# Self-attention: a third slot for the stacked keys and queries, loaded one step further ahead, and the denominators' reciprocal cut into quarters between the maxima

A Trainium2 kernel in raw Bass, reviewed for correctness before it was run.

## The reference

~~~python
import numpy as np
import jax
import jax.numpy as jnp
def _softmax(x, axis=-1):
    return jax.nn.softmax(x, axis=axis)
def _gelu(x):
    return jax.nn.gelu(x, approximate=True)
def _silu(x):
    return jax.nn.silu(x)
def _sigmoid(x):
    return jax.nn.sigmoid(x)
def _layernorm(x, axis=-1, eps=1e-05):
    m = jnp.mean(x, axis=axis, keepdims=True)
    v = jnp.var(x, axis=axis, keepdims=True)
    return (x - m) / jnp.sqrt(v + eps)
def _scatter_add(tgt, idx, src, axis=0):
    return tgt.at[idx].add(src)
def _segment_sum(src, seg, n):
    return jax.ops.segment_sum(src, seg, n)
kernel_name = 'mk_perceiver_d1_seqx_r2_1553c7'
def setup_inputs(seed: int=0):
    np.random.seed(seed)
    _w = jnp.asarray
    def _rec_inputs():
        import jax
        import jax.numpy as jnp
        _rk = jax.random.key(seed)
        x = -0.0002928 + 1 * jax.random.normal(jax.random.fold_in(_rk, 1), (2, 512, 512), jnp.float32)
        _lenS = 512 - jax.random.randint(jax.random.fold_in(_rk, 7), (2,), 0, max(1, 512 // 4) + 1, jnp.int32)
        _lenS2 = 8192 - jax.random.randint(jax.random.fold_in(_rk, 8), (2,), 0, max(1, 8192 // 4) + 1, jnp.int32)
        _ctx_1024P = jax.random.normal(jax.random.fold_in(_rk, 11), (2, 16, 512), jnp.float32)
        _ctx_1024c = jax.random.dirichlet(jax.random.fold_in(_rk, 511), 0.3 * jnp.ones((16,), jnp.float32), (2, 8192))
        _ctx_1024t = jnp.einsum('bsk,bkd->bsd', _ctx_1024c, _ctx_1024P)
        _ctx_1024t = _ctx_1024t * jax.lax.rsqrt(jnp.mean(jnp.square(_ctx_1024t)) + 1e-12) * 0.953939
        ctx_1024 = 4.13588e-05 + 0.999923 * (_ctx_1024t + 0.3 * jax.random.normal(jax.random.fold_in(_rk, 611), (2, 8192, 512), jnp.float32))
        return (x, ctx_1024)
    x, ctx_1024 = _rec_inputs()
    def _L0_xattn_setup():
        import jax, jax.numpy as jnp
        import numpy as np
        EMBED_DIM = 512
        NUM_HEADS = 16
        HEAD_DIM = EMBED_DIM // NUM_HEADS
        key = jax.random.key(seed)
        ks = jax.random.split(key, 11)
        B, Q, K = (4, 512, 1024)
        s = 1.0 / np.sqrt(EMBED_DIM)
        return {'query': jax.random.normal(ks[0], (B, Q, EMBED_DIM), jnp.float32), 'key': jax.random.normal(ks[1], (B, K, EMBED_DIM), jnp.float32), 'value': jax.random.normal(ks[2], (B, K, EMBED_DIM), jnp.float32), 'Wq': jax.random.normal(ks[3], (EMBED_DIM, EMBED_DIM), jnp.float32) * s, 'bq': jnp.zeros((EMBED_DIM,), jnp.float32), 'Wk': jax.random.normal(ks[4], (EMBED_DIM, EMBED_DIM), jnp.float32) * s, 'bk': jnp.zeros((EMBED_DIM,), jnp.float32), 'Wv': jax.random.normal(ks[5], (EMBED_DIM, EMBED_DIM), jnp.float32) * s, 'bv': jnp.zeros((EMBED_DIM,), jnp.float32), 'Wo': jax.random.normal(ks[6], (EMBED_DIM, EMBED_DIM), jnp.float32) * s, 'bo': jnp.zeros((EMBED_DIM,), jnp.float32)}
    _L0_xattn_all = _L0_xattn_setup()
    _L0_xattn_in = {k: v for k, v in _L0_xattn_all.items() if k in ('Wq', 'bq', 'Wk', 'bk', 'Wv', 'bv', 'Wo', 'bo')}
    del _L0_xattn_all
    def _L0_attn_setup():
        import jax, jax.numpy as jnp
        import numpy as np
        SEQLEN, K, OLDK, HEADS = (1024, 512, 512, 16)
        BASE = 10000.0
        def rope(x):
            t = x.shape[1]
            half = K // 2
            theta = 1.0 / BASE ** (jnp.arange(half, dtype=jnp.float32) / half)
            ang = jnp.arange(t, dtype=jnp.float32)[:, None] * theta[None, :]
            cos, sin = (jnp.cos(ang), jnp.sin(ang))
            xr = x.reshape(x.shape[0], t, half, 2)
            xe, xo = (xr[..., 0], xr[..., 1])
            re = xe * cos - xo * sin
            im = xe * sin + xo * cos
            return jnp.stack([re, im], axis=-1).reshape(x.shape)
        key = jax.random.key(seed)
        ks = jax.random.split(key, 5)
        b = 4
        x = jax.random.normal(ks[0], (b, SEQLEN, OLDK), jnp.float32)
        sc_in = 1.0 / np.sqrt(OLDK).astype(np.float32)
        Wq = jax.random.normal(ks[1], (K, OLDK), jnp.float32) * sc_in
        Wk = jax.random.normal(ks[2], (K, OLDK), jnp.float32) * sc_in
        Wv = jax.random.normal(ks[3], (K, OLDK), jnp.float32) * sc_in
        Wu = jax.random.normal(ks[4], (K, K), jnp.float32) * (1.0 / np.sqrt(K).astype(np.float32))
        bu = jnp.zeros((K,), jnp.float32)
        return {'x': x, 'Wq': Wq, 'Wk': Wk, 'Wv': Wv, 'Wu': Wu, 'bu': bu}
    _L0_attn_all = _L0_attn_setup()
    _L0_attn_in = {k: v for k, v in _L0_attn_all.items() if k in ('Wq', 'Wk', 'Wv', 'Wu', 'bu')}
    del _L0_attn_all
    def _L0_ffn_setup():
        import jax, jax.numpy as jnp
        import numpy as np
        B, S, H, E = (4, 1024, 512, 8)
        key = jax.random.key(seed)
        k1, k2, k3 = jax.random.split(key, 3)
        scale_w = 1.0 / np.sqrt(H)
        return {'x': jax.random.normal(k1, (B, S, H), dtype=jnp.float32), 'router_w': jax.random.normal(k2, (H, E), dtype=jnp.float32) * scale_w, 'router_b': jnp.zeros((E,), dtype=jnp.float32), 'expert_w': jax.random.normal(k3, (E, H, H), dtype=jnp.float32) * scale_w, 'expert_b': jnp.zeros((E, H), dtype=jnp.float32)}
    _L0_ffn_all = _L0_ffn_setup()
    _L0_ffn_in = {k: v for k, v in _L0_ffn_all.items() if k in ('router_w', 'router_b', 'expert_w', 'expert_b')}
    del _L0_ffn_all
    return {'x': x, 'ctx_1024': ctx_1024, 'L0_xattn_Wq': _L0_xattn_in['Wq'], 'L0_xattn_bq': _L0_xattn_in['bq'], 'L0_xattn_Wk': _L0_xattn_in['Wk'], 'L0_xattn_bk': _L0_xattn_in['bk'], 'L0_xattn_Wv': _L0_xattn_in['Wv'], 'L0_xattn_bv': _L0_xattn_in['bv'], 'L0_xattn_Wo': _L0_xattn_in['Wo'], 'L0_xattn_bo': _L0_xattn_in['bo'], 'L0_attn_Wq': _L0_attn_in['Wq'], 'L0_attn_Wk': _L0_attn_in['Wk'], 'L0_attn_Wv': _L0_attn_in['Wv'], 'L0_attn_Wu': _L0_attn_in['Wu'], 'L0_attn_bu': _L0_attn_in['bu'], 'L0_ffn_router_w': _L0_ffn_in['router_w'], 'L0_ffn_router_b': _L0_ffn_in['router_b'], 'L0_ffn_expert_w': _L0_ffn_in['expert_w'], 'L0_ffn_expert_b': _L0_ffn_in['expert_b']}
def reference(x, ctx_1024, L0_xattn_Wq, L0_xattn_bq, L0_xattn_Wk, L0_xattn_bk, L0_xattn_Wv, L0_xattn_bv, L0_xattn_Wo, L0_xattn_bo, L0_attn_Wq, L0_attn_Wk, L0_attn_Wv, L0_attn_Wu, L0_attn_bu, L0_ffn_router_w, L0_ffn_router_b, L0_ffn_expert_w, L0_ffn_expert_b):
    import jax
    import jax.numpy as jnp
    def _L0_xattn_ref(query, key, value, Wq, bq, Wk, bk, Wv, bv, Wo, bo):
        import jax, jax.numpy as jnp
        import numpy as np
        EMBED_DIM = 512
        NUM_HEADS = 16
        HEAD_DIM = EMBED_DIM // NUM_HEADS
        B = query.shape[0]
        q = query @ Wq.T + bq
        k = key @ Wk.T + bk
        v = value @ Wv.T + bv
        q = q.reshape(B, -1, NUM_HEADS, HEAD_DIM)
        k = k.reshape(B, -1, NUM_HEADS, HEAD_DIM)
        v = v.reshape(B, -1, NUM_HEADS, HEAD_DIM)
        scores = jnp.einsum('bqhd,bkhd->bhqk', q, k) / np.sqrt(HEAD_DIM).astype(np.float32)
        probs = jax.nn.softmax(scores, axis=-1)
        out = jnp.einsum('bhqk,bkhd->bqhd', probs, v)
        out = out.reshape(B, -1, EMBED_DIM)
        return out @ Wo.T + bo
    def _L0_attn_ref(x, Wq, Wk, Wv, Wu, bu):
        import jax, jax.numpy as jnp
        import numpy as np
        SEQLEN, K, OLDK, HEADS = (1024, 512, 512, 16)
        BASE = 10000.0
        def rope(x):
            t = x.shape[1]
            half = K // 2
            theta = 1.0 / BASE ** (jnp.arange(half, dtype=jnp.float32) / half)
            ang = jnp.arange(t, dtype=jnp.float32)[:, None] * theta[None, :]
            cos, sin = (jnp.cos(ang), jnp.sin(ang))
            xr = x.reshape(x.shape[0], t, half, 2)
            xe, xo = (xr[..., 0], xr[..., 1])
            re = xe * cos - xo * sin
            im = xe * sin + xo * cos
            return jnp.stack([re, im], axis=-1).reshape(x.shape)
        b, t, _ = x.shape
        h = HEADS
        s = K // h
        q = rope(x @ Wq.T)
        k = rope(x @ Wk.T)
        v = x @ Wv.T
        q = q.reshape(b, t, h, s).transpose(0, 2, 1, 3)
        k = k.reshape(b, t, h, s).transpose(0, 2, 1, 3)
        v = v.reshape(b, t, h, s).transpose(0, 2, 1, 3)
        dot = jnp.einsum('bhqd,bhkd->bhqk', q, k) / jnp.sqrt(jnp.float32(s))
        att = jax.nn.softmax(dot, axis=-1)
        out = jnp.einsum('bhqk,bhkd->bhqd', att, v)
        out = out.transpose(0, 2, 1, 3).reshape(b, t, h * s)
        return out @ Wu.T + bu
    def _L0_ffn_ref(x, router_w, router_b, expert_w, expert_b):
        import jax, jax.numpy as jnp
        import numpy as np
        B, S, H, E = (4, 1024, 512, 8)
        b, s, h = x.shape
        xt = x.reshape(b * s, h)
        logits = xt @ router_w + router_b
        probs = jax.nn.softmax(logits, axis=-1)
        gate = jnp.max(probs, axis=-1)
        idx = jnp.argmax(probs, axis=-1)
        out_all = jnp.einsum('th,ehd->ted', xt, expert_w) + expert_b[None, :, :]
        e_out = jnp.take_along_axis(out_all, idx[:, None, None], axis=1)[:, 0, :]
        y = gate[:, None] * e_out
        return y.reshape(b, s, h)
    x = x + _L0_xattn_ref(_layernorm(x, axis=-1), ctx_1024, ctx_1024, L0_xattn_Wq, L0_xattn_bq, L0_xattn_Wk, L0_xattn_bk, L0_xattn_Wv, L0_xattn_bv, L0_xattn_Wo, L0_xattn_bo)
    x = x + _L0_attn_ref(_layernorm(x, axis=-1), L0_attn_Wq, L0_attn_Wk, L0_attn_Wv, L0_attn_Wu, L0_attn_bu)
    x = x + _L0_ffn_ref(_layernorm(x, axis=-1), L0_ffn_router_w, L0_ffn_router_b, L0_ffn_expert_w, L0_ffn_expert_b)
    return x
_drawn_inputs = setup_inputs
def setup_inputs(seed=0):
    import zlib
    import numpy as np
    out = dict(_drawn_inputs(seed))
    spreads = {'L0_xattn_bq': (0.0, 0.1),
     'L0_xattn_bk': (0.0, 0.8),
     'L0_xattn_bv': (0.0, 0.1),
     'L0_xattn_bo': (0.0, 0.1),
     'L0_attn_bu': (0.0, 0.1),
     'L0_ffn_router_b': (0.0, 0.1),
     'L0_ffn_expert_b': (0.0, 0.287)}
    factors = {}
    for name, (base, spread) in spreads.items():
        noise = np.random.default_rng([zlib.crc32(name.encode()), seed]).standard_normal(out[name].shape)
        drawn = base * np.exp(spread * noise) if base else spread * noise
        out[name] = jnp.asarray(drawn.astype(out[name].dtype))
    for name, factor in factors.items():
        out[name] = (out[name] * factor).astype(out[name].dtype)
    return out
~~~

## The kernel before

This version passed the check below.

Parts that the change does not touch are left out, as marked.

~~~python
from contextlib import ExitStack
import concourse.bass as bass
from concourse import mybir
F32 = mybir.dt.float32
F32R = mybir.dt.float32r
ALU = mybir.AluOpType
ACT = mybir.ActivationFunctionType
AX_X = mybir.AxisListType.X
P = 128
B = 2
T = 512
D = 512
DT = D // P
H = 16
HD = D // H
HG = P // HD
G = H // HG
KC = 512
KT = KC // P
TT = T // P
SCALE = float(HD) ** -0.5
EPS = 1e-5
STACK = 3 * HD
NT = B * TT
E = 8
ROWS = STACK + HG
BIG = 1e30
def fp(ap):
    return ap.bitcast(F32)
class Norm:
    def __init__(self, nc, ctx, tag, x, ident):
        sb = lambda name, shape, dt=F32: ctx.enter_context(nc.sbuf_tensor(f"{tag}_{name}", shape, dt))
        sem = lambda name: ctx.enter_context(nc.semaphore(f"{tag}_{name}"))
        self.x, self.ident = x, ident
        self.ps = ctx.enter_context(nc.psum_tensor(f"{tag}_ps_turn", [P, 2, 512], F32))
# ... lines 36 to 52 left out
    def vector_4_apply(self, dve):
        y, w, step = self.rstd, self.work, self.vector_steps
        dve.wait_ge(self.std_done, 1)
        dve.reciprocal(y[:], self.std[:]).then_inc(step, 1)
        dve.wait_ge(step, 2 * NT + 2)
        dve.tensor_tensor(w[:], y[:], y[:], ALU.mult).then_inc(step, 1)
# ... lines 59 to 80 left out
    def scalar_6_hi(self, act):
        for k in range(B * DT):
            act.wait_ge(self.turned, k + 1)
            act.activation(self.hi[:, k % DT, self._tokens(k)], self.ps[:, k % 2, :], ACT.Copy).then_inc(self.hi_done, 1)
    def vector_7_lo(self, dve):
        for k in range(B * DT):
# ... lines 87 to 95 left out
def project_queries(nc, x, wq, bq, ident, q_split):
    with ExitStack() as ctx:
        sb = lambda name, shape, dt=F32: ctx.enter_context(nc.sbuf_tensor(name, shape, dt))
        sem = lambda name: ctx.enter_context(nc.semaphore(name))
        ps_q = ctx.enter_context(nc.psum_tensor("a_ps_q", [P, 2, 512], F32))
# ... lines 101 to 111 left out
        def _(sp):
# ... lines 113 to 117 left out
            for m in range(B * G):
                sp.wait_ge(qh_done, m + 1)
                sp.dma_start(q_split[m // G, 0, m % G], fp(qh[:, m % 2, :])).then_inc(q_stored[m % 2], 16)
                sp.wait_ge(ql_done, m + 1)
                sp.dma_start(q_split[m // G, 1, m % G], fp(ql[:, m % 2, :])).then_inc(q_stored[m % 2], 16)
            for stored in q_stored:
                sp.wait_ge(stored, 16 * B * G)
        @block.scalar
        def _(act):
            act.wait_ge(w_in, 16)
            act.activation(wh[:], w[:], ACT.Copy).then_inc(wh_done, 1)
            norm.scalar_3_root(act)
            norm.scalar_6_hi(act)
# ... lines 131 to 138 left out
        def _(dve):
# ... lines 140 to 143 left out
            dve.wait_ge(wh_done, 1)
            dve.tensor_tensor(wl[:], w[:], fp(wh[:]), ALU.subtract).then_inc(wl_done, 1)
            norm.vector_4_apply(dve)
            norm.vector_7_lo(dve)
            for m in range(B * G):
                dve.wait_ge(qh_done, m + 1)
                dve.scalar_tensor_tensor(ql[:, m % 2, :], ps_q[:, m % 2, :], bias[:, m % G:m % G + 1],
                                         fp(qh[:, m % 2, :]), ALU.add, ALU.subtract).then_inc(ql_done, 1)
        @block.tensor
        def _(pe):
# ... lines 154 to 156 left out
            for m in range(B * G):
# ... lines 158 to 161 left out
                exact_product(pe, ps_q[:, m % 2, :], lambda part, d: (wh, wl)[part][:, d, g * P:(g + 1) * P],
                              lambda part, d: (norm.hi, norm.lo)[part][:, d, b * T:(b + 1) * T]).then_inc(q_mm, 1)
def cross_attention(nc, ctx_t, wk, bk, wv, bv, ident, onehot, q_split, attended, CH):
    STEPS = CH * G
    NCH = B * CH
    with ExitStack() as ctx:
        sb = lambda name, shape, dt=F32: ctx.enter_context(nc.sbuf_tensor(name, shape, dt))
        sem = lambda name: ctx.enter_context(nc.semaphore(name))
        bank = lambda name, n=1: ctx.enter_context(nc.psum_tensor(name, [P, n, 512], F32))
# ... lines 171 to 212 left out
        def _(sp):
# ... lines 214 to 217 left out
            sp.dma_start(prob[:, 1], wv).then_inc(c_in, 16)
            sp.dma_start(psum4[STACK:P], onehot).then_inc(c_in, 16)
            sp.dma_start(raw[:], ctx_t[0]).then_inc(raw_in, 16)
            sp.wait_ge(ctx_lo, DT)
            sp.dma_start(raw[:], ctx_t[1]).then_inc(raw_in, 16)
            def stack_k(k, slot, par, free=None):
# ... lines 224 to 226 left out
                for j in range(HG):
                    rows = slice(HD * j, HD * (j + 1))
                    for q in range(2):
                        sp.dma_start(fp(kst[HD * q:HD * (q + 1), slot, j, :]), fp(knh[rows, par, :])).then_inc(kst_in[par], 16)
                sp.wait_ge(k_lo, k + 1)
                for j in range(HG):
                    rows = slice(HD * j, HD * (j + 1))
                    sp.dma_start(fp(kst[2 * HD:STACK, slot, j, :]), fp(knl[rows, par, :])).then_inc(kst_in[par], 16)
            stack_k(0, 0, 0)
            stack_k(1, 1, 1)
            stack_k(2, 2, 0)
            with sp.Fori(0, B) as b:
                for g in range(G):
                    for q, part in enumerate((0, 1, 0)):
                        src = q_split[bass.ds(b, 1), part, g].rearrange("o (j r) t -> r (o j) t", j=HG)
                        sp.dma_start(fp(qst[HD * q:HD * (q + 1), g]), src).then_inc(qst_in, 16)
                with sp.Fori(0, CH // 2) as c2:
                    for u in range(2):
                        for g in range(G):
                            C = b * CH + c2 * 2 + u
                            N = C * G + g
# ... lines 248 to 259 left out
        def _(act):
            act.wait_ge(c_in, 96)
            act.activation(wkh[:], prob[:, 0], ACT.Copy).then_inc(w_split, 1)
            act.activation(wvh[:], prob[:, 1], ACT.Copy).then_inc(w_split, 1)
            act.activation(idr[:], idn[:], ACT.Copy).then_inc(w_split, 1)
            for g in range(G):
                act.activation(kst[STACK:P, g], psum4[STACK:P], ACT.Copy).then_inc(w_split, 1)
            def split_hi(C, half):
                act.wait_ge(raw_in, 16 * C + 16)
                s = slice(2 * half, 2 * half + 2)
                act.activation(chi[:, s, :], raw[:, s, :], ACT.Copy).then_inc(ctx_hi, 1)
            def k_evac(k, proj, g, par, loaded=None):
                act.wait_ge(proj_mm, proj)
# ... lines 273 to 280 left out
            def shift_copy(M, g):
                act.wait_ge(shift_mm, M + 1)
                act.activation(qst[STACK:ROWS, g, 0], ps_x[STACK:ROWS, 0, :],
                               ACT.Copy).then_inc(shift_in, 1)
            def scale_exp(M):
                act.wait_ge(drop_made, M + 1)
                act.wait_ge(scale_made, M + 1)
                act.activation(scale_t[:], drop[:].rearrange("p (t j) -> p t j", t=TT).unsqueeze(3).to_broadcast(
                    [P, TT, HG, HD]), ACT.Exp, scale=SCALE).then_inc(scale_made, 1)
            def exps(N, b, t, heads):
                for j in heads:
# ... lines 292 to 294 left out
                    act.wait_ge(score_mm, 16 * N + 4 * t + j + 1)
                    act.activation(prob[:, t, j, :], ps_s[:, j % 2, :], ACT.Exp, scale=SCALE).then_inc(exp_done, 1)
            split_hi(0, 0)
            split_hi(0, 1)
# ... lines 299 to 302 left out
            with act.Fori(0, B) as b:
                shift_copy(b * (STEPS + 1), 0)
                scale_exp(b * (STEPS + 1))
                with act.Fori(0, CH // 2) as c2:
                    for u in range(2):
                        for g in range(G):
                            C = b * CH + c2 * 2 + u
                            N = C * G + g
                            exps(N, b, 0, range(4))
                            act.wait_ge(scale_mm, N + 1)
                            act.wait_ge(scaled, N + 1)
                            act.copy(scale_b[:], ps_x[:, 0, :]).then_inc(scale_in, 1)
                            k_evac(N + 3, n_proj(N) + 1, (g + 3) % G, (g + 1) % 2, n_stacked(C, g + 1))
                            if g == 0:
# ... lines 317 to 330 left out
        def _(dve):
            dve.memset(ones[:], 1.0).then_inc(ready, 1)
            dve.memset(val[:, 1, KT - 1], 0.0).then_inc(ready, 1)
            dve.memset(fp(nmax_w[:]), 0.0).then_inc(shift_in, 1)
            dve.memset(scale_t[:], 0.0).then_inc(scale_made, 1)
            dve.memset(nmax_new[:].bitcast(F32), BIG).then_inc(shift_in_2, 1)
            dve.memset(acc_o[:], 0.0).then_inc(o_added, 1)
            dve.memset(acc_d[:], 0.0).then_inc(d_added, 1)
            dve.memset(ps_o[:], 0.0).then_inc(pv_mm, 4)
            dve.memset(fp(nmax[:]), BIG).then_inc(nmax_kept, 1)
            dve.memset(scale_b[:], 0.0).then_inc(scaled, 1)
            dve.memset(tile_max[:], 0.0).then_inc(max_read, 16)
            dve.wait_ge(w_split, 2)
            dve.tensor_tensor(wkl[:], prob[:, 0], fp(wkh[:]), ALU.subtract).then_inc(w_split, 1)
            dve.tensor_tensor(wvl[:], prob[:, 1], fp(wvh[:]), ALU.subtract).then_inc(w_split, 1)
            dve.wait_ge(w_split, 9)
            dve.memset(prob[:], 0.0).then_inc(exp_done, 16)
            dve.memset(psum4[:], 0.0).then_inc(summed, 3)
            def split_lo(C, d):
                dve.wait_ge(ctx_hi, 2 * C + 1 + d // 2)
                dve.tensor_tensor(clo[:, d, :], raw[:, d, :], fp(chi[:, d, :]), ALU.subtract).then_inc(ctx_lo, 1)
            def k_evac(k, g, par):
                dve.wait_ge(k_hi, k + 1)
                dve.scalar_tensor_tensor(knl[:, par, :], ps_p[:, 0, :], bk_s[:, g:g + 1], fp(knh[:, par, :]),
                                         ALU.add, ALU.subtract).then_inc(k_lo, 1)
            def maxima(M, first, n):
                for k in range(first, first + n):
                    j, t = k // TT, k % TT
# ... lines 359 to 361 left out
            def update_max(M, b, g):
# ... lines 363 to 366 left out
                dve.wait_ge(nmax_made, M + 1)
                dve.wait_ge(shift_in, M + 1)
                dve.tensor_copy(nmax_w[:, :, STACK:ROWS], fp(nmax_new[:]).rearrange("p (t j) -> p t j", t=TT)
                                ).then_inc(nmax_wide, 1)
                dve.wait_ge(scale_made, M + 1)
                dve.tensor_tensor(drop[:], fp(nmax_new[:]), fp(nmax[:, g, :]), ALU.subtract).then_inc(drop_made, 1)
                dve.wait_ge(drop_made, M + 1)
                dve.tensor_copy(nmax[:, g, :], fp(nmax_new[:])).then_inc(nmax_kept, 1)
            def shift_copy(M, g):
                dve.wait_ge(shift_in, M + 2)
                for j in range(1, HG):
                    dve.tensor_copy(qst[STACK:ROWS, g, j], fp(qst[STACK:ROWS, g, 0])).then_inc(shift_in_2, 1)
            def add_out(N, b, g):
                dve.wait_ge(pv_mm, n_pv(N, b, -1))
                dve.wait_ge(scaled, N + 1)
                dve.tensor_tensor(acc_o[:, g, :], ps_o[:, 0, :], acc_o[:, g, :], ALU.add).then_inc(o_added, 1)
            def add_den(N, b, g):
                dve.wait_ge(den_mm, N + b + 1)
                dve.tensor_tensor(acc_d[:, g, :], ps_d[:, 0, :], acc_d[:, g, :], ALU.add).then_inc(d_added, 1)
            for d in range(DT):
                split_lo(0, d)
# ... lines 388 to 390 left out
            with dve.Fori(0, B) as b:
                dve.wait_ge(nmax_kept, b * (STEPS + 2) + 1)
                dve.memset(fp(nmax[:]), BIG).then_inc(nmax_kept, 1)
                maxima(b * (STEPS + 1), 0, 16)
                update_max(b * (STEPS + 1), b, 0)
                shift_copy(b * (STEPS + 1), 0)
                with dve.Fori(0, CH // 2) as c2:
                    for u in range(2):
                        for g in range(G):
                            C = b * CH + c2 * 2 + u
                            N = C * G + g
                            M = N + b + 1
# ... lines 403 to 414 left out
                N = (b + 1) * STEPS
                add_out(N, b, G - 1)
                add_den(N, b, G - 1)
                dve.wait_ge(d_added, n_added(N, b))
                dve.reciprocal(acc_d[:], acc_d[:]).then_inc(inv_made, 1)
                dve.wait_ge(inv_made, b + 1)
                dve.tensor_tensor(acc_o[:], acc_o[:], acc_d[:], ALU.mult).then_inc(norm_mul, 1)
# ... lines 422 to 427 left out
        def _(pool):
            with pool.Fori(0, B) as b:
                with pool.Fori(0, STEPS // G) as c:
                    for g in range(G):
                        N = (b * CH + c) * G + g
# ... lines 433 to 446 left out
        def _(pe):
            pe.wait_ge(ready, 2)
            pe.wait_ge(w_split, 9)
            def project_k(part, g):
                wp, cp = ((wkh, chi), (wkh, clo), (wkl, chi))[part]
                for d in range(DT):
                    mm = pe.matmul(ps_p[:, 0, :], wp[:, d, g * P:(g + 1) * P], cp[:, d, :],
                                   start=(part == 0 and d == 0), stop=(part == 2 and d == DT - 1))
                if part == 2:
                    mm.then_inc(proj_mm, 1)
            def project_v(part, t):
                cp, wp = ((chi, wvh), (chi, wvl), (clo, wvh))[part]
                for d in range(DT):
# ... lines 460 to 490 left out
            def scale_rows(N, b):
                pe.wait_ge(scale_made, N + b + 2)
                pe.wait_ge(shift_in, N + b + 2)
                for t in range(TT):
                    mm = pe.transpose(ps_x[:, 0, t * P:(t + 1) * P], scale_t[:, t].rearrange("p j r -> p (j r)"), idn[:])
# ... lines 496 to 509 left out
            with pe.Fori(0, B) as b:
# ... lines 511 to 513 left out
                for k in range(16):
                    max_scores(M0, 0, k)
                pe.wait_ge(shift_in, M0 + 1)
                shift_rows(M0)
                pe.wait_ge(o_added, b * (STEPS + 1) + 1)
# ... lines 519 to 523 left out
                with pe.Fori(0, CH // 2) as c2:
                    for u in range(2):
                        for g in range(G):
                            C = b * CH + c2 * 2 + u
                            N = C * G + g
                            M = N + b + 1
# ... lines 530 to 535 left out
                            peak(1)
                            pe.wait_ge(shift_in, N + b + 2)
                            score(0, 0)
                            pe.wait_ge(shift_in_2, 3 * (N + b) + 2)
# ... lines 540 to 589 left out
                N = (b + 1) * STEPS
                values(N - 1, 1, G - 1, 3)
                denominators(N, b)
class Merge:
    def __init__(self, nc, ctx, tag):
        sb = lambda name, shape, dt=F32: ctx.enter_context(nc.sbuf_tensor(f"{tag}_{name}", shape, dt))
        sem = lambda name: ctx.enter_context(nc.semaphore(f"{tag}_{name}"))
        self.ps = ctx.enter_context(nc.psum_tensor(f"{tag}_ps_merge", [P, 2, 512], F32))
# ... lines 598 to 610 left out
    def scalar_2_hi(self, act):
        act.wait_ge(self.w_in, 16)
        act.activation(self.wh[:], self.w[:], ACT.Copy).then_inc(self.wh_done, 1)
        for b in range(B):
            act.wait_ge(self.o_in[b], 16)
            act.activation(self.oh[:, b], self.o[:, b], ACT.Copy).then_inc(self.oh_done, 1)
    def gpsimd_2_bias(self, pool):
        pool.wait_ge(self.bias_in, 16)
# ... lines 619 to 622 left out
    def vector_3_lo(self, dve):
        dve.wait_ge(self.wh_done, 1)
        dve.tensor_tensor(self.wl[:], self.w[:], fp(self.wh[:]), ALU.subtract).then_inc(self.wl_done, 1)
        for b in range(B):
            dve.wait_ge(self.oh_done, b + 1)
            dve.tensor_tensor(self.ol[:, b], self.o[:, b], fp(self.oh[:, b]), ALU.subtract).then_inc(self.ol_done, 1)
    def tensor_4_product(self, pe):
        pe.wait_ge(self.wl_done, 1)
        for i in range(NT):
# ... lines 632 to 635 left out
            exact_product(pe, self.ps[:, i % 2, :], lambda part, d: (self.oh, self.ol)[part][:, b, d, t * P:(t + 1) * P],
                          lambda part, d: (self.wh, self.wl)[part][:, d, :]).then_inc(self.mm, 1)
    def vector_5_add(self, dve, i):
        dve.wait_ge(self.mm, i + 1)
# ... lines 640 to 642 left out
def project_self(nc, x, attended, wo, bo, w_qkv, cos, sin, ident, x1, qk_split, v_out):
    with ExitStack() as ctx:
        sb = lambda name, shape, dt=F32: ctx.enter_context(nc.sbuf_tensor(name, shape, dt))
        sem = lambda name: ctx.enter_context(nc.semaphore(name))
        idn = sb("c_id", [P, P])
        merge = Merge(nc, ctx, "cm")
        ps_e = ctx.enter_context(nc.psum_tensor("c_ps_pair", [P, 2, 2, 512], F32))
# ... lines 650 to 664 left out
        PAIRS = 2 * B * 2
        @block.sync
        def _(sp):
# ... lines 668 to 680 left out
            for m in range(PAIRS):
                which, b, e = m // (2 * B), (m // 2) % B, m % 2
                for r in range(2):
                    rows = slice(r * HD // 2, (r + 1) * HD // 2)
                    for part, src, done in ((0, part_h, ph_done), (1, part_l, pl_done)):
                        sp.wait_ge(done, 2 * m + r + 1)
                        dst = qk_split[b, which, part, 2 * e:2 * e + 2, :, rows].rearrange("g j r t -> (g j) r t")
                        sp.dma_start(dst, fp(src[:, m % 2, r, :])).then_inc(parts_out[m % 2], 16)
            for i in range(NT):
                sp.wait_ge(v_done, i + 1)
# ... lines 691 to 709 left out
        def _(act):
            merge.scalar_2_hi(act)
            def weights(n):
# ... lines 713 to 715 left out
                if n == 2:
                    act.wait_ge(pair_mm, PAIRS // 2)
                act.activation(parts[n][0][:], merge.w[:], ACT.Copy).then_inc(wh_done, 1)
            weights(0)
            norm.scalar_3_root(act)
            norm.scalar_6_hi(act)
            weights(1)
            for m in range(PAIRS):
                for r in range(2):
                    act.wait_ge(turns, 2 * m + r + 1)
                    if m >= 2:
                        act.wait_ge(parts_out[m % 2], 64 * (m // 2))
                    act.activation(part_h[:, m % 2, r, :], turned_qk[:, r], ACT.Copy).then_inc(ph_done, 1)
                if m == PAIRS // 2:
                    weights(2)
# ... lines 731 to 736 left out
        def _(dve):
# ... lines 738 to 742 left out
            def weights(n):
                dve.wait_ge(wh_done, n + 1)
                high, low = parts[n]
                dve.tensor_tensor(low[:], merge.w[:], fp(high[:]), ALU.subtract).then_inc(wl_done, 1)
            weights(0)
            norm.vector_4_apply(dve)
            norm.vector_7_lo(dve)
            weights(1)
            dve.wait_ge(c_in, 48)
            for m in range(PAIRS):
                e = m % 2
                dve.wait_ge(pair_mm, m + 1)
                if m:
                    dve.wait_ge(turns, 2 * m)
                for n, (half, tab) in enumerate(((0, 0), (1, 1), (0, 1), (1, 0))):
                    dve.tensor_tensor(prod[:, n], ps_e[:, m % 2, half, :], table[:, tab, e, :], ALU.mult).then_inc(mults, 1)
                for r in range(2):
                    dve.wait_ge(ph_done, 2 * m + r + 1)
                    dve.tensor_tensor(part_l[:, m % 2, r, :], turned_qk[:, r], fp(part_h[:, m % 2, r, :]),
                                      ALU.subtract).then_inc(pl_done, 1)
                if m == PAIRS // 2:
                    weights(2)
        @block.tensor
        def _(pe):
            pe.wait_ge(c_in, 48)
            merge.tensor_4_product(pe)
            norm.tensor_5_turn(pe)
            for m in range(PAIRS):
                b, e = (m // 2) % B, m % 2
                pe.wait_ge(wl_done, 1 + m // (2 * B))
                pe.wait_ge(norm.lo_done, DT * (b + 1))
                if m >= 2:
                    pe.wait_ge(mults, 4 * (m - 1))
                for half in range(2):
                    c = (2 * half + e) * P
                    mm = exact_product(pe, ps_e[:, m % 2, half, :], lambda part, d: parts[m // (2 * B)][part][:, d, c:c + P],
                                       lambda part, d: (norm.hi, norm.lo)[part][:, d, b * T:(b + 1) * T])
                mm.then_inc(pair_mm, 1)
            pe.wait_ge(wl_done, 3)
            for i in range(NT):
                if i < 2:
                    pe.wait_ge(mults, 4 * (PAIRS - 1))
                else:
                    pe.wait_ge(v_done, i - 1)
                exact_product(pe, ps_e[:, 0, i % 2, :], lambda part, d: (norm.hi, norm.lo)[part][:, d, i * P:(i + 1) * P],
                              lambda part, d: parts[2][part][:, d, :]).then_inc(v_mm, 1)
def self_attention(nc, qk_split, v_in, ident, onehot, attended):
    STEPS = B * G
    with ExitStack() as ctx:
        sb = lambda name, shape, dt=F32: ctx.enter_context(nc.sbuf_tensor(name, shape, dt))
        sem = lambda name: ctx.enter_context(nc.semaphore(name))
        bank = lambda name, n=1: ctx.enter_context(nc.psum_tensor(name, [P, n, 512], F32))
        ps_s, ps_m, ps_o, ps_d, ps_x = (bank("d_ps_score", 2), bank("d_ps_max", 2), bank("d_ps_out", 2),
                                        bank("d_ps_den"), bank("d_ps_turn"))
        idn, idr, ones = sb("d_idn", [P, P]), sb("d_idr", [P, P], F32R), sb("d_ones", [P, HD])
        hot = sb("d_hot", [P, HG, T])
        kst, qst = sb("d_kst", [P, 2, HG, T], F32R), sb("d_qst", [P, 2, HG, T], F32R)
        val = sb("d_val", [P, B, TT, D])
        prob, pair = sb("d_prob", [P, TT, HG, T]), sb("d_pair", [P, 2, HG, T])
        tile_max, nmax_w = sb("d_tile_max", [P, TT, HG]), sb("d_nmax_w", [P, TT, P], F32R)
        inv, out = sb("d_inv", [P, T]), sb("d_out", [P, 2, T])
        c_in, v_in_sem, zeroed, consts = sem("d_c_in"), sem("d_v_in"), sem("d_zeroed"), sem("d_consts")
        stack_in = [sem("d_stack_in0"), sem("d_stack_in1")]
        max_mm, max_read, wide = sem("d_max_mm"), sem("d_max_read"), sem("d_wide")
        shift_mm, shift_in = sem("d_shift_mm"), sem("d_shift_in")
        score_mm, exp_done, pv_mm, summed, den_mm = (sem("d_score_mm"), sem("d_exp_done"), sem("d_pv_mm"),
                                                     sem("d_summed"), sem("d_den_mm"))
        inv_done, out_done, out_sent = sem("d_inv_done"), sem("d_out_done"), [sem("d_out_sent0"), sem("d_out_sent1")]
        block = ctx.enter_context(nc.Block())
        @block.sync
        def _(sp):
            sp.dma_start(idn[:], ident).then_inc(c_in, 16)
            sp.dma_start(hot[STACK:P], onehot).then_inc(c_in, 16)
            def stacks(n):
                b, g = n // G, n % G
                for which, dst, order in ((1, kst, (0, 0, 1)), (0, qst, (0, 1, 0))):
                    for q, part in enumerate(order):
                        sp.dma_start(fp(dst[HD * q:HD * (q + 1), n % 2]), qk_split[b, which, part, g].rearrange(
                            "j r t -> r j t")).then_inc(stack_in[n % 2], 16)
            stacks(0)
            for b in range(B):
                sp.dma_start(val[:, b], v_in[b]).then_inc(v_in_sem, 16)
            stacks(1)
            for n in range(STEPS):
                if n + 2 < STEPS:
                    sp.wait_ge(score_mm, 16 * (n + 1))
                    stacks(n + 2)
                sp.wait_ge(out_done, n + 1)
                sp.dma_start(attended[n // G, :, n % G, :], out[:, n % 2, :]).then_inc(out_sent[n % 2], 16)
            for sent in out_sent:
                sp.wait_ge(sent, 8 * STEPS)
        @block.gpsimd
        def _(pool):
            for n in range(STEPS):
                for k in range(2):
                    pool.wait_ge(exp_done, 16 * n + 8 * k + 8)
                    if n:
                        pool.wait_ge(den_mm, n)
                    pool.tensor_tensor(pair[:, k], prob[:, 2 * k], prob[:, 2 * k + 1], ALU.add).then_inc(summed, 1)
        @block.scalar
        def _(act):
            act.wait_ge(c_in, 32)
            act.activation(idr[:], idn[:], ACT.Copy).then_inc(consts, 1)
            for s in range(2):
                act.activation(kst[STACK:P, s], hot[STACK:P], ACT.Copy).then_inc(consts, 1)
            def shift_copy(n):
                act.wait_ge(shift_mm, n + 1)
                for j in range(HG):
                    act.activation(qst[STACK:ROWS, n % 2, j], ps_x[STACK:ROWS, 0, :], ACT.Copy).then_inc(shift_in, 1)
            shift_copy(0)
            for n in range(STEPS):
                for t in range(TT):
                    for j in range(HG):
                        if t == 3 and j == 2 and n + 1 < STEPS:
                            shift_copy(n + 1)
                        if n and j == 0:
                            act.wait_ge(pv_mm, 4 * (n - 1) + t + 1)
                            act.wait_ge(summed, 2 * (n - 1) + t // 2 + 1)
                        act.wait_ge(score_mm, 16 * n + 4 * t + j + 1)
                        act.activation(prob[:, t, j, :], ps_s[:, j % 2, :], ACT.Exp, scale=SCALE).then_inc(exp_done, 1)
        @block.vector
        def _(dve):
            dve.memset(ones[:], 1.0).then_inc(zeroed, 1)
            dve.memset(fp(nmax_w[:]), 0.0).then_inc(zeroed, 1)
            def maxima(n, first, count):
                for k in range(first, first + count):
                    dve.wait_ge(max_mm, 16 * n + k + 1)
                    dve.tensor_reduce(tile_max[:, k % TT, k // TT:k // TT + 1], ps_m[:, k % 2, :], AX_X, ALU.max,
                                      negate=True).then_inc(max_read, 1)
            def shift(n):
                dve.wait_ge(max_read, 16 * n + 16)
                if n:
                    dve.wait_ge(shift_mm, n)
                else:
                    dve.wait_ge(zeroed, 2)
                dve.tensor_copy(nmax_w[:, :, STACK:ROWS], tile_max[:]).then_inc(wide, 1)
            def finish(n):
                dve.wait_ge(den_mm, n + 1)
                if n:
                    dve.wait_ge(out_done, n)
                dve.reciprocal(inv[:], ps_d[:, 0, :]).then_inc(inv_done, 1)
                dve.wait_ge(inv_done, n + 1)
                if n >= 2:
                    dve.wait_ge(out_sent[n % 2], 16 * (n // 2))
                dve.wait_ge(pv_mm, 4 * n + 4)
                dve.tensor_tensor(out[:, n % 2, :], ps_o[:, n % 2, :], inv[:], ALU.mult).then_inc(out_done, 1)
            maxima(0, 0, 16)
            shift(0)
            for n in range(STEPS):
                if n + 1 < STEPS:
                    maxima(n + 1, 0, 10)
                if n:
                    finish(n - 1)
                if n + 1 < STEPS:
                    maxima(n + 1, 10, 6)
                    shift(n + 1)
            finish(STEPS - 1)
        @block.tensor
        def _(pe):
            pe.wait_ge(zeroed, 2)
            pe.wait_ge(consts, 3)
            def max_scores(n, k):
                s, j, t = n % 2, k // TT, k % TT
                if 16 * n + k >= 2:
                    pe.wait_ge(max_read, 16 * n + k - 1)
                pe.matmul(ps_m[:, k % 2, :], qst[0:STACK, s, j, t * P:(t + 1) * P], kst[0:STACK, s, j, :],
                          start=True, stop=True).then_inc(max_mm, 1)
            def shift_rows(n):
                pe.wait_ge(wide, n + 1)
                for t in range(TT):
                    mm = pe.matmul(ps_x[:, 0, t * P:(t + 1) * P], nmax_w[:, t, :], idr[:], start=True, stop=True)
                mm.then_inc(shift_mm, 1)
            def values(n, t):
                pe.wait_ge(exp_done, 16 * n + 4 * t + 4)
                for j in range(HG):
                    c = ((n % G) * HG + j) * HD
                    mm = pe.matmul(ps_o[j * HD:(j + 1) * HD, n % 2, :], val[:, n // G, t, c:c + HD], prob[:, t, j, :],
                                   start=(t == 0), stop=(t == TT - 1))
                mm.then_inc(pv_mm, 1)
            def denominators(n):
                pe.wait_ge(summed, 2 * n + 2)
                if n:
                    pe.wait_ge(inv_done, n)
                for k in range(2):
                    for j in range(HG):
                        mm = pe.matmul(ps_d[j * HD:(j + 1) * HD, 0, :], ones[:], pair[:, k, j, :], start=(k == 0), stop=(k == 1))
                mm.then_inc(den_mm, 1)
            def scores(n, t, j):
                if 16 * n + 4 * t + j >= 2:
                    pe.wait_ge(exp_done, 16 * n + 4 * t + j - 1)
                pe.matmul(ps_s[:, j % 2, :], kst[0:ROWS, n % 2, j, t * P:(t + 1) * P], qst[0:ROWS, n % 2, j, :],
                          start=True, stop=True).then_inc(score_mm, 1)
            pe.wait_ge(stack_in[0], 96)
            for k in range(16):
                max_scores(0, k)
            shift_rows(0)
            pe.wait_ge(v_in_sem, 16 * B)
            for n in range(STEPS):
                last = n + 1 == STEPS
                peak = lambda k: None if last else max_scores(n + 1, k)
                if not last:
                    pe.wait_ge(stack_in[(n + 1) % 2], 96 * ((n + 1) // 2 + 1))
                peak(0)
                peak(1)
                if n:
                    values(n - 1, 3)
                peak(2)
                for j in range(HG):
                    pe.wait_ge(shift_in, HG * n + j + 1)
                    scores(n, 0, j)
                    if j < 3:
                        peak(3 + j)
                scores(n, 1, 0)
                peak(6)
                scores(n, 1, 1)
                peak(7)
                if n >= 2:
                    pe.wait_ge(out_done, n - 1)
                values(n, 0)
                peak(8)
                scores(n, 1, 2)
                if n:
                    denominators(n - 1)
                peak(9)
                scores(n, 1, 3)
                for j in range(HG):
                    scores(n, 2, j)
                    peak(10 + j)
                    if j == 1:
                        values(n, 1)
                peak(14)
                scores(n, 3, 0)
                peak(15)
                values(n, 2)
                scores(n, 3, 1)
                if not last:
                    shift_rows(n + 1)
                scores(n, 3, 2)
# ... lines 981 to 983 left out
def experts(nc, x1, attended, wu, bu, ident, router_w, router_b, index, expert_w, expert_b, out):
    with ExitStack() as ctx:
        sb = lambda name, shape, dt=F32: ctx.enter_context(nc.sbuf_tensor(name, shape, dt))
        sem = lambda name: ctx.enter_context(nc.semaphore(name))
        idn = sb("e_id", [P, P])
        ps_y = ctx.enter_context(nc.psum_tensor("e_ps_y", [P, 2, 512], F32))
        ps_r = ctx.enter_context(nc.psum_tensor("e_ps_router", [P, 512], F32))
        ps_c = ctx.enter_context(nc.psum_tensor("e_ps_coef", [P, 512], F32))
# ... lines 992 to 1027 left out
        def _(act):
            act.wait_ge(c_in, 80)
            act.activation(rwh[:], rw[:], ACT.Copy).then_inc(rwh_done, 1)
            merge.scalar_2_hi(act)
            norm.scalar_3_root(act)
            norm.scalar_6_hi(act)
            def weights(e, slot, free=None):
                act.wait_ge(raw_in, 16 * e + 16)
                if free is not None:
                    act.wait_ge(y_mm, free)
                act.activation(wh[:, slot], raw[:], ACT.Copy).then_inc(wh_done, 1)
            weights(0, 0)
            act.wait_ge(chain, 3)
# ... lines 1041 to 1050 left out
        def _(dve):
            dve.wait_ge(rwh_done, 1)
            dve.tensor_tensor(rwl[:], rw[:], fp(rwh[:]), ALU.subtract).then_inc(rwl_done, 1)
            merge.vector_3_lo(dve)
            for i in range(NT):
# ... lines 1056 to 1060 left out
            def weights(e, slot):
                dve.wait_ge(wh_done, e + 1)
                dve.tensor_tensor(wl[:, slot], raw[:], fp(wh[:, slot]), ALU.subtract).then_inc(wl_done, 1)
            steps = [0]
            def link(ins):
# ... lines 1066 to 1106 left out
        def _(pe):
# ... lines 1108 to 1128 left out
            def apply(e, slot, first=False):
                pe.wait_ge(wl_done, e + 1)
                for i in range(NT):
# ... lines 1132 to 1135 left out
                    exact_product(pe, ps_y[:, i % 2, :], lambda part, d: (norm.hi, norm.lo)[part][:, d, i * P:(i + 1) * P],
                                  lambda part, d: (wh, wl)[part][:, slot, d, :]).then_inc(y_mm, 1)
            apply(0, 0, True)
            apply(1, 1)
# ... lines 1140 to 1142 left out
def perceiver_block(nc, a, out):
    scratch = lambda name, shape: nc.dram_tensor(name, shape, F32, kind="Internal").ap()
# ... lines 1145 to 1155 left out
def kernel(**inputs):
# ... lines 1157 to 1173 left out
    arrays = {
# ... lines 1175 to 1183 left out
        "router_w": tiles(x["L0_ffn_router_w"]), "router_b": np.ascontiguousarray(np.tile(x["L0_ffn_router_b"], NT)).reshape(1, NT, E),
# ... lines 1185 to 1191 left out
    for name, a in arrays.items():
        feed[f"in_{name}"] = np.ascontiguousarray(a)
        ins[name] = nc.dram_tensor(f"in_{name}", a.shape, F32, kind="ExternalInput").ap()
    out = nc.dram_tensor("out", (B, T, D), F32, kind="ExternalOutput").ap()
# ... lines 1196 to 1199 left out
~~~

## The change

The change lets the loads of the stacked keys and queries run three steps ahead instead of two. `kst` and `qst` get `SLOTS = 3` slots, three stacks are loaded up front, and step n+3 is loaded as soon as the scores of step n are finished. On the Vector engine the long reciprocal of the denominators becomes four reciprocals of 128 columns, placed between single maxima of the next step, so that TensorE waits less for a free `ps_m` bank.

~~~diff
--- before.py
+++ after.py
@@ -787,17 +787,18 @@
                 exact_product(pe, ps_e[:, 0, i % 2, :], lambda part, d: (norm.hi, norm.lo)[part][:, d, i * P:(i + 1) * P],
                               lambda part, d: parts[2][part][:, d, :]).then_inc(v_mm, 1)
 def self_attention(nc, qk_split, v_in, ident, onehot, attended):
     STEPS = B * G
+    SLOTS = 3
     with ExitStack() as ctx:
         sb = lambda name, shape, dt=F32: ctx.enter_context(nc.sbuf_tensor(name, shape, dt))
         sem = lambda name: ctx.enter_context(nc.semaphore(name))
         bank = lambda name, n=1: ctx.enter_context(nc.psum_tensor(name, [P, n, 512], F32))
         ps_s, ps_m, ps_o, ps_d, ps_x = (bank("d_ps_score", 2), bank("d_ps_max", 2), bank("d_ps_out", 2),
                                         bank("d_ps_den"), bank("d_ps_turn"))
         idn, idr, ones = sb("d_idn", [P, P]), sb("d_idr", [P, P], F32R), sb("d_ones", [P, HD])
         hot = sb("d_hot", [P, HG, T])
-        kst, qst = sb("d_kst", [P, 2, HG, T], F32R), sb("d_qst", [P, 2, HG, T], F32R)
+        kst, qst = sb("d_kst", [P, SLOTS, HG, T], F32R), sb("d_qst", [P, SLOTS, HG, T], F32R)
         val = sb("d_val", [P, B, TT, D])
         prob, pair = sb("d_prob", [P, TT, HG, T]), sb("d_pair", [P, 2, HG, T])
         tile_max, nmax_w = sb("d_tile_max", [P, TT, HG]), sb("d_nmax_w", [P, TT, P], F32R)
         inv, out = sb("d_inv", [P, T]), sb("d_out", [P, 2, T])
@@ -816,18 +817,19 @@
             def stacks(n):
                 b, g = n // G, n % G
                 for which, dst, order in ((1, kst, (0, 0, 1)), (0, qst, (0, 1, 0))):
                     for q, part in enumerate(order):
-                        sp.dma_start(fp(dst[HD * q:HD * (q + 1), n % 2]), qk_split[b, which, part, g].rearrange(
+                        sp.dma_start(fp(dst[HD * q:HD * (q + 1), n % SLOTS]), qk_split[b, which, part, g].rearrange(
                             "j r t -> r j t")).then_inc(stack_in[n % 2], 16)
             stacks(0)
             for b in range(B):
                 sp.dma_start(val[:, b], v_in[b]).then_inc(v_in_sem, 16)
             stacks(1)
+            stacks(2)
             for n in range(STEPS):
-                if n + 2 < STEPS:
+                if n + 3 < STEPS:
                     sp.wait_ge(score_mm, 16 * (n + 1))
-                    stacks(n + 2)
+                    stacks(n + 3)
                 sp.wait_ge(out_done, n + 1)
                 sp.dma_start(attended[n // G, :, n % G, :], out[:, n % 2, :]).then_inc(out_sent[n % 2], 16)
             for sent in out_sent:
                 sp.wait_ge(sent, 8 * STEPS)
@@ -842,14 +844,14 @@
         @block.scalar
         def _(act):
             act.wait_ge(c_in, 32)
             act.activation(idr[:], idn[:], ACT.Copy).then_inc(consts, 1)
-            for s in range(2):
+            for s in range(SLOTS):
                 act.activation(kst[STACK:P, s], hot[STACK:P], ACT.Copy).then_inc(consts, 1)
             def shift_copy(n):
                 act.wait_ge(shift_mm, n + 1)
                 for j in range(HG):
-                    act.activation(qst[STACK:ROWS, n % 2, j], ps_x[STACK:ROWS, 0, :], ACT.Copy).then_inc(shift_in, 1)
+                    act.activation(qst[STACK:ROWS, n % SLOTS, j], ps_x[STACK:ROWS, 0, :], ACT.Copy).then_inc(shift_in, 1)
             shift_copy(0)
             for n in range(STEPS):
                 for t in range(TT):
                     for j in range(HG):
@@ -875,35 +877,46 @@
                     dve.wait_ge(shift_mm, n)
                 else:
                     dve.wait_ge(zeroed, 2)
                 dve.tensor_copy(nmax_w[:, :, STACK:ROWS], tile_max[:]).then_inc(wide, 1)
-            def finish(n):
+            def inverse(n, q):
                 dve.wait_ge(den_mm, n + 1)
                 if n:
                     dve.wait_ge(out_done, n)
-                dve.reciprocal(inv[:], ps_d[:, 0, :]).then_inc(inv_done, 1)
-                dve.wait_ge(inv_done, n + 1)
+                tokens = slice(q * P, (q + 1) * P)
+                dve.reciprocal(inv[:, tokens], ps_d[:, 0, tokens]).then_inc(inv_done, 1)
+            def finish(n):
+                dve.wait_ge(inv_done, TT * (n + 1))
                 if n >= 2:
                     dve.wait_ge(out_sent[n % 2], 16 * (n // 2))
                 dve.wait_ge(pv_mm, 4 * n + 4)
                 dve.tensor_tensor(out[:, n % 2, :], ps_o[:, n % 2, :], inv[:], ALU.mult).then_inc(out_done, 1)
             maxima(0, 0, 16)
             shift(0)
             for n in range(STEPS):
-                if n + 1 < STEPS:
-                    maxima(n + 1, 0, 10)
+                last = n + 1 == STEPS
+                if not last:
+                    maxima(n + 1, 0, 9)
                 if n:
+                    for q in range(TT):
+                        inverse(n - 1, q)
+                        if not last:
+                            maxima(n + 1, 9 + q, 1)
                     finish(n - 1)
-                if n + 1 < STEPS:
-                    maxima(n + 1, 10, 6)
+                elif not last:
+                    maxima(n + 1, 9, 4)
+                if not last:
+                    maxima(n + 1, 13, 3)
                     shift(n + 1)
+            for q in range(TT):
+                inverse(STEPS - 1, q)
             finish(STEPS - 1)
         @block.tensor
         def _(pe):
             pe.wait_ge(zeroed, 2)
-            pe.wait_ge(consts, 3)
+            pe.wait_ge(consts, 1 + SLOTS)
             def max_scores(n, k):
-                s, j, t = n % 2, k // TT, k % TT
+                s, j, t = n % SLOTS, k // TT, k % TT
                 if 16 * n + k >= 2:
                     pe.wait_ge(max_read, 16 * n + k - 1)
                 pe.matmul(ps_m[:, k % 2, :], qst[0:STACK, s, j, t * P:(t + 1) * P], kst[0:STACK, s, j, :],
                           start=True, stop=True).then_inc(max_mm, 1)
@@ -921,17 +934,17 @@
                 mm.then_inc(pv_mm, 1)
             def denominators(n):
                 pe.wait_ge(summed, 2 * n + 2)
                 if n:
-                    pe.wait_ge(inv_done, n)
+                    pe.wait_ge(inv_done, TT * n)
                 for k in range(2):
                     for j in range(HG):
                         mm = pe.matmul(ps_d[j * HD:(j + 1) * HD, 0, :], ones[:], pair[:, k, j, :], start=(k == 0), stop=(k == 1))
                 mm.then_inc(den_mm, 1)
             def scores(n, t, j):
                 if 16 * n + 4 * t + j >= 2:
                     pe.wait_ge(exp_done, 16 * n + 4 * t + j - 1)
-                pe.matmul(ps_s[:, j % 2, :], kst[0:ROWS, n % 2, j, t * P:(t + 1) * P], qst[0:ROWS, n % 2, j, :],
+                pe.matmul(ps_s[:, j % 2, :], kst[0:ROWS, n % SLOTS, j, t * P:(t + 1) * P], qst[0:ROWS, n % SLOTS, j, :],
                           start=True, stop=True).then_inc(score_mm, 1)
             pe.wait_ge(stack_in[0], 96)
             for k in range(16):
                 max_scores(0, k)
~~~

## The check

The check is the build for the chip, then a run in the instruction-level simulator with its race detector on. The run must end, and the outputs must be finite and agree with the reference within bounds. The ways it can end:

A. it passes
B. a data race: two accesses to the same memory (SBUF, PSUM or DRAM) that nothing orders, a PSUM bank conflict among them
C. a semaphore race: a wait that different increments can meet, or an increment or clear that is not ordered with a wait and can change what the wait sees
D. deadlock or hang: instructions wait on each other for ever, whether the build finds the cycle, the simulator stops, or the run times out
E. NaN or inf turns up in an output or on the way
F. wrong values: finite, but they differ from the reference by more than the check allows
G. a read of memory that was never written or still holds another tile's data, or an access out of bounds
H. the build refuses the kernel: no space, an operand or instruction that the hardware rules do not allow, or a check of the builder such as low-precision accumulation
I. the chip stops the program with an error

## The review, before the run

Numbers: HG = 4, G = 4, STEPS = 8. Each `stacks(n)` issues six DMAs and adds 96 to one semaphore.

**Load semaphores (least trust).** The data now rotate over three slots, but the increments still go to `stack_in[n % 2]`. SP issues `stacks(0)`, the two `val` loads, `stacks(1)` and `stacks(2)` with no wait between them. `stacks(0)` and `stacks(2)` both add 96 to `stack_in[0]`.

TensorE's first use is guarded by `pe.wait_ge(stack_in[0], 96)`. Up to 192 can now be in flight at that wait, so 96 can be made of part of stack 0 and part of stack 2. The wait no longer proves that slot 0 of `kst` and `qst` has landed before `max_scores(0, 0)`.

Issue order on one SP queue does not close this. The Trainium skill's "DMA: Bandwidth & Descriptors" says that completion is not FIFO per issuing engine and asks for one semaphore per in-flight slot. About 5 MiB lies between the start of stack 0 and the start of stack 2, so the values would probably be right in a timed run. A detector that reasons about order should still object.

In the old code `stacks(2)` came after `sp.wait_ge(score_mm, 16)`, which TensorE reaches only after passing the 96 wait. Moving it into the prologue removed that edge.

**Later loads.** `stacks(n + 3)` raises `stack_in[(n + 1) % 2]` after `score_mm` reaches 16(n+1). TensorE waits for stack n+1 on that semaphore at the top of step n, before those scores. Stack 3 therefore follows the wait for stack 1, and stack 4 follows the 192 wait in step 1. The targets `96 * ((n + 1) // 2 + 1)` are right, so only the prologue overlaps.

**Slot reuse.** `stacks(n + 3)` overwrites slot n % 3 after all 16 scores of step n, and TensorE issued the max scores of step n before them: safe. `shift_copy(n + 1)` writes rows 96–99 of a slot last read in step n−2: safe. The `kst` one-hot rows are written three times, and `consts` reaches 4 = `1 + SLOTS`: safe.

**Quartered reciprocal.** `inv_done` rises 4 per step. `finish(n)` waits for 4(n+1), and `denominators(n)` waits for 4n before overwriting `ps_d`. `inverse(n, q)` waits for `out_done` n before replacing `inv`, so the previous multiply is finished. The four slices cover all 512 columns.

**Maxima order.** With a preceding step the order is k = 0–8, then 9–12 interleaved, then 13–15. For n = 0 it is 9, 4 and 3 maxima. Both give 16 in ascending k, so `max_read` and `max_mm` keep their meaning. The last step takes none.

**Deadlock.** The Vector engine stops at `den_mm` n after reading k = 8. TensorE reaches `denominators(n - 1)` after `peak(8)`, which needs reads only up to k = 6, so there is no cycle. `finish(n - 1)` comes before maximum 13, and `values(n + 1, 0)` needs it only in the next step. SP issues stack 3 before it waits on `out_done` 1, so TensorE's step 2 can be fed.

**Space.** `kst` and `qst` grow to 24 KiB each per partition. With `prob` 32, `pair` 16, `val` 16 and `hot` 8 KiB and the small tiles, the total is near 130 KiB, which fits. PSUM still uses 2+2+2+1+1 = 8 banks.

**Numerics.** The arithmetic is the same and only sliced differently; every slice is written before it is read.

**Repair.** Use three semaphores indexed by `n % SLOTS` with waits of `96 * (n // SLOTS + 1)`. `stacks(n + 3)` then shares its semaphore with stack n, whose wait has long passed.

Chances: A 6%, B 8%, C 82%, D 1%, E 0.5%, F 0.5%, G 1%, H 0.5%, I 0.5%.
Forecast: C.

## The result

The version failed with a semaphore race.

~~~text
SemaphoreRace: PE (I-7033) waits for semaphore $194 d_stack_in0 >= 96, which can be met by SP (I-6142) (incremented it to 16), SP (I-6143) (incremented it to 32), SP (I-6144) (incremented it to 48), SP (I-6145) (incremented it to 64), SP (I-6146) (incremented it to 80), SP (I-6147) (incremented it to 96) and also by SP (I-6156) (incremented it to 112), SP (I-6157) (incremented it to 128), SP (I-6158) (incremented it to 144), SP (I-6159) (incremented it to 160), SP (I-6160) (incremented it to 176), SP (I-6161) (incremented it to 192): on hardware the wait may pass after either.
~~~

## The repair

A later version passed the same check. Against the failing version:

~~~diff
--- before.py
+++ after.py
@@ -818,18 +818,19 @@
                 b, g = n // G, n % G
                 for which, dst, order in ((1, kst, (0, 0, 1)), (0, qst, (0, 1, 0))):
                     for q, part in enumerate(order):
                         sp.dma_start(fp(dst[HD * q:HD * (q + 1), n % SLOTS]), qk_split[b, which, part, g].rearrange(
                             "j r t -> r j t")).then_inc(stack_in[n % 2], 16)
             stacks(0)
             for b in range(B):
                 sp.dma_start(val[:, b], v_in[b]).then_inc(v_in_sem, 16)
             stacks(1)
+            sp.wait_ge(max_mm, 1)
             stacks(2)
             for n in range(STEPS):
                 if n + 3 < STEPS:
                     sp.wait_ge(score_mm, 16 * (n + 1))
                     stacks(n + 3)
                 sp.wait_ge(out_done, n + 1)
                 sp.dma_start(attended[n // G, :, n % G, :], out[:, n % 2, :]).then_inc(out_sent[n % 2], 16)
             for sent in out_sent:
                 sp.wait_ge(sent, 8 * STEPS)
~~~

## Why

**The fault.** After the change SP issues its first loads with no wait between them:

`stacks(0)`
`sp.dma_start(val[:, b], v_in[b]).then_inc(v_in_sem, 16)` (twice)
`stacks(1)`
`stacks(2)`

The data go to slots `n % SLOTS`, which are three. The completions still go to `stack_in[n % 2]`, which are two. `stacks(0)` and `stacks(2)` therefore write different slots but raise the same semaphore, `d_stack_in0`.

Each `stacks` call issues six DMAs of 16, so it adds 96. TensorE's first guard is `pe.wait_ge(stack_in[0], 96)`. It is meant to say that stack 0 has landed. With both stacks in flight, up to 192 can arrive, and any mix that reaches 96 opens the wait.

**The message.** It names exactly these two groups: I-6142 to I-6147 take the semaphore to 96, and I-6156 to I-6161 take it from 112 to 192. The eight numbers between them fit the two `val` loads and the six DMAs of `stacks(1)`, which raise other semaphores. The waiter, I-7033, waits for 96 on `d_stack_in0`; in the code shown only the wait in front of `max_scores(0, k)` has that semaphore and value.

**Why the earlier version passed.** There `stacks(2)` was issued in the first trip of SP's loop, after `sp.wait_ge(score_mm, 16)`. TensorE makes those 16 scores after its wait for 96, so stack 2 could not raise the semaphore until that wait had passed. Moving `stacks(2)` into the prologue dropped this edge, and nothing replaced it.

**Why only this pair.** In the loop, `stacks(n + 3)` shares its semaphore with stack n+1 and comes after `score_mm` reaches 16(n+1). TensorE waits for stack n+1 at the top of step n, before that step's scores. Stack 3 follows the wait for stack 1, and stack 4 follows the wait for 192 on `stack_in[0]`.

**The repair.** It is one line, `sp.wait_ge(max_mm, 1)`, before `stacks(2)`. `max_mm` is raised by the matmul in `max_scores`. Its first increment comes from `max_scores(0, 0)`, which stands after the wait for 96 in TensorE's program. None of stack 2's increments can now come before that wait has passed, so 96 can be made only of stack 0's six DMAs.

This is a cure and not a silencing: the edge is real, and the wait again proves that slot 0 is loaded. No cycle arises, since `max_scores(0, 0)` needs stack 0, `zeroed` and `consts`, but not stack 2. Stack 2 can still load during the other maxima of step 0, so most of the lead is kept.

The later version passed with this line alone. The quartered reciprocal, the new waits on `inv_done`, the order of the maxima and the third slot itself all stay in it, and so are not at fault by themselves.

Three semaphores indexed by `n % SLOTS`, with waits of `96 * (n // SLOTS + 1)`, should remove the fault too; not run.

**Not settled.** The run does not show whether TensorE ever read a slot that was not yet loaded. The message reports the ambiguous wait and says nothing about the values.

## On a chip

It could do harm: the Trainium skill's "DMA: Bandwidth & Descriptors" says that DMAs need not complete in issue order, and that with two in flight on one semaphore a wait can pass before the first has fully landed, with stale reads seen on trn2 in one test program. Here TensorE would then read parts of `kst` and `qst` that have not been loaded. By the code's shapes about 3.5 MiB of other loads are issued between stack 0 and stack 2, so it may rarely happen; nothing shown measures that on this kernel.

## The review in hindsight

The review was right in letter and cause. The deciding step was to set the slot index `n % SLOTS` beside the semaphore index `stack_in[n % 2]` and then to ask which DMAs could be in flight at `pe.wait_ge(stack_in[0], 96)`. It counted 192 against 96 and named the lost edge, `sp.wait_ge(score_mm, 16)`, as what had kept the old version safe.

It also refused to take the issue order on one SP queue as a proof, although it thought the values would probably be right. Its claim that "only the prologue overlaps" is borne out: the repair touches the prologue alone and passes. Its proposed repair differs from the one that was run and remains untested. No real flaw shows.

## What to carry to other kernels

When a buffer gets more slots, check that its completion semaphores rotate with the slots, or that, between two loads that share one, the issuing engine still waits for the first or for something that comes after a wait for it, or that the consumer waits for the sum of both. When a load moves from a loop into the prologue, name the wait it used to stand behind, what that wait ordered, and what orders it now. For every DMA wait, add up all increments of DMAs that can have been issued before it passes, landed or not; if the sum exceeds the target and nothing holds the later DMAs back until the earlier load has landed, that wait alone does not prove that the earlier load has landed.
